# A change to a kernel

A Trainium2 kernel in raw Bass. Each change is traced through the code before it is run; then its result is given, and at the end why.

## The inputs

From the reference program:

~~~python
kernel_name = 'mk_xattn_ffn_d1_seqx_r8_42ee46'
~~~

The reference program's inputs, by name, type and shape:

~~~text
x: float32 [16, 100, 256]
ctx_2048: float32 [16, 1444, 256]
L0_xattn_Wq: float32 [256, 256]
L0_xattn_bq: float32 [256]
L0_xattn_Wkv: float32 [256, 512]
L0_xattn_bkv: float32 [512]
L0_xattn_Wp: float32 [256, 256]
L0_xattn_bp: float32 [256]
L0_ffn_Wr: float32 [256, 8]
L0_ffn_br: float32 [8]
L0_ffn_W1: float32 [256, 1024]
L0_ffn_b1: float32 [1024]
L0_ffn_W2: float32 [1024, 256]
L0_ffn_b2: float32 [256]
L0_ffn_A1: float32 [8, 16, 256]
L0_ffn_B1: float32 [8, 1024, 16]
L0_ffn_A2: float32 [8, 16, 1024]
L0_ffn_B2: float32 [8, 256, 16]
~~~

## The kernel

This version passes the check below. Parts that the changes do not touch are left out, as marked.

~~~python
from contextlib import ExitStack
import concourse.bass as bass
import numpy as np
from concourse import mybir
F32 = mybir.dt.float32
BF16 = mybir.dt.bfloat16
F16 = mybir.dt.float16
ALU = mybir.AluOpType
ACT = mybir.ActivationFunctionType
AX = mybir.AxisListType
RMAX = bass.bass_isa.ReduceOp.max
ds = bass.ds
P = 128
BATCH, SEQ, D = 16, 100, 256
H, HD = 16, 16
NQ = BATCH * SEQ
NK = 16 * 1444
E, R, FF = 8, 16, 1024
DC = D // P
FC = FF // P
LORA_SCALE = 2.0
EPS = 1e-5
QMAX = 127.0
PMAX = 255.0
SMIN = 1e-8
RNE = 12582912.0
HALF_RANGE = 1024.0
QT_TILES = 13
NQP = QT_TILES * P
XTILES = 16
TPS = 4
STEP = TPS * P
Q_STEPS = XTILES // TPS
K_STEPS = NK // STEP
STEPS = Q_STEPS + K_STEPS + 1
RING = 3
LOOP_AT = Q_STEPS + 1
LOOP_N = (STEPS - 1 - RING - LOOP_AT) // RING
BODIES = 12
CHUNKS = 2 * BODIES
CSTEP = 962
CSIZE = NK - (CHUNKS - 1) * CSTEP
CHALF = CSIZE // 2
JOBS = 2 * QT_TILES
BLOCKS, BODY_C = 4, 3
QB = NQ // BLOCKS
GROUPS, GT = 15, 4
BTILES = GROUPS * GT
TILES = BODY_C * BTILES + 1
LASTK = NK - P
DUP = BODY_C * BTILES * P - LASTK
YR = 5
LAG_SUM, LAG_PV = 2, 3
SINGLE = (2, 6, 10, 14)
JOBS_AT = [1 if s in SINGLE else 2 for s in range(GROUPS)]
SHARED = [g for g in range(GROUPS) if g + 2 not in SINGLE]
REGION = BTILES * P
REGIONS = [(0, REGION), (REGION, REGION), (2 * REGION, NK - 2 * REGION)]
KROWS = ((0, 0), (16, 0), (32, 0), (48, 1), (64, 1), (80, 2))
QROWS = ((0, 0), (16, 1), (32, 2), (48, 0), (64, 1), (80, 0))
NROW = 6 * HD
MROW = NROW + 3
ACT_TILES, POOL_TILES = slice(2, 3), slice(3, 4)
VCH = 20
VPARTS = GROUPS // 5
SLOTS_BLOCK = BODY_C * JOBS + 2
SLOTS_HEAD = BLOCKS * SLOTS_BLOCK + 2
assert sum(JOBS_AT) == JOBS and CSIZE % 2 == 0 and DUP == 64
assert Q_STEPS + 1 + RING * LOOP_N <= STEPS - 2
EPI_SLOT = 6
ITEMS = FC * E
BATCH_I = 8
AR, CR = 4, 16
R_STEPS = 8 + 2 * 9 + 1
class Step:
    def __init__(self, first, i=None):
        self.first, self.i = first, i
        self.n = first if i is None else first + RING * i
        self.r = first % RING
    def uses(self, since):
        u = (self.first - since) // RING + 1
        return u if self.i is None else u + self.i
    def __add__(self, k):
        return Step(self.first + k, self.i)
def prep_slots(eng, slot):
    for k in range(-1, LOOP_AT):
        slot(Step(k))
    with eng.Fori(0, LOOP_N) as i:
        for s in range(RING):
            slot(Step(LOOP_AT + s, i))
    for k in range(LOOP_AT + RING * LOOP_N, STEPS + 1):
        slot(Step(k))
def has(k, first=0):
    return k.i is not None or first <= k.first < STEPS
def build(nc, x, ctx, Wq, bq, Wkv, bkv, Wp, bp, Wr, br, W1, b1, W2, b2, A1, B1, A2, B2, out):
    stack = ExitStack()
    with stack:
        def sem(name):
            return stack.enter_context(nc.semaphore(name))
        def dram(name, shape, dt):
            return nc.dram_tensor(name, shape, dt, kind="Internal").ap()
        def tensors(st):
            return lambda name, shape, dt: st.enter_context(nc.sbuf_tensor(name, shape, dt))
        kT_d = dram("kT_parts", (3, D, NK), BF16)
        qT_d = dram("qT_parts", (3, D, XTILES * P), BF16)
        v32_d = dram("v_float", (TILES * P, D), F32)
        v_d = dram("v_int", (H * 9, P, VCH * HD), BF16)
        vx_d = dram("v_int_last", (H, P, HD), BF16)
        x_rows, ctx_rows = x.rearrange("b s d -> (b s) d"), ctx.rearrange("b s d -> (b s) d")
        psum = stack.enter_context(nc.psum_tensor("psum", [P, 8, 512], F32))
        sb = tensors(stack)
        identf = sb("identf", [P, P], F32)
        identb = sb("identb", [P, P], BF16)
        ones = sb("ones", [P, 1], F32)
        ones_x = sb("ones_x", [P, 1], F32)
        sel = sb("sel", [P, HD + 1], F32)
        vabs = sb("vabs", [P, D], F32)
        vscale = sb("vscale", [P, D], F32)
        vinv = sb("vinv", [P, D], F32)
        vmax = sb("vmax", [P, D], F32)
        O = sb("O", [SEQ, BLOCKS * H + 1, BLOCKS, HD], F32)
        with ExitStack() as st:
            sb = tensors(st)
            src = sb("src", [P, RING, TPS, D], F32)
            srcT = sb("srcT", [P, RING, DC, STEP], F32)
            kv = sb("kv", [P, RING, TPS, 2 * D], F32)
            kq = sb("kq", [P, RING, TPS * H, HD], F32)
            kscale = sb("kscale", [P, RING, TPS * H], F32)
# ... lines 129 to 137 left out
            xsq = sb("xsq", [P, QT_TILES, D], F32)
            stat = sb("stat", [P, 3, QT_TILES], F32)
        with ExitStack() as st:
            sb = tensors(st)
            K3 = sb("K3", [P, 2, NK], BF16)
            QT = sb("QT", [P, 3, NQP], BF16)
            mpart = sb("mpart", [P, QT_TILES, CHUNKS], F32)
            mx = sb("mx", [P, 3, QT_TILES], F32)
            m3 = sb("m3", [P, 3, QT_TILES], BF16)
            mT = sb("mT", [3 * QT_TILES, P], BF16)
            vwin = sb("vwin", [P, VPARTS, VCH, HD], BF16)
            vxw = sb("vxw", [P, HD], BF16)
            pv_s = sb("pv_s", [P, QB], F32)
# ... lines 151 to 212 left out
        src_turned, src_copied = sem("src_turned"), sem("src_copied")
        projected, biased = sem("projected"), sem("biased")
        abs_done, scale_done, inv_done, scaled, rounded_k, kprime = (
            sem("abs_done"), sem("scale_done"), sem("inv_done"), sem("scaled"), sem("rounded_k"), sem("kprime"))
        k_turned, part0, rest0, part1, part2 = sem("k_turned"), sem("part0"), sem("rest0"), sem("part1"), sem("part2")
        v_step_max, v_max = sem("v_step_max"), sem("v_max")
        k_stored = [sem(f"k_stored{r}") for r in range(RING)]
        v_stored = [sem(f"v_stored{r}") for r in range(RING)]
        v_absmax, v_scaled = sem("v_absmax"), sem("v_scaled")
        vin_in, vin_scaled, vo_ready, vo_stored = sem("vin_in"), sem("vin_scaled"), sem("vo_ready"), sem("vo_stored")
        vx_in, vx_scaled, vx_round, vx_zero, vx_stored = sem("vx_in"), sem("vx_scaled"), sem("vx_round"), sem("vx_zero"), sem("vx_stored")
        k_in = [sem(f"k_in{r}") for r in range(3)]
        q_in, m_in = sem("q_in"), sem("m_in")
        v_in = [sem(f"v_in{q}") for q in range(VPARTS)]
        vxw_in = sem("vxw_in")
        main_init, ones_ready, ring_init = sem("main_init"), sem("ones_ready"), sem("ring_init")
        s1_ready, s1_free = sem("s1_ready"), sem("s1_free")
        m_step, m3_ready, mt_copied = sem("m_step"), sem("m3_ready"), sem("mt_copied")
# ... lines 231 to 247 left out
        def wait_prep_stores(eng):
            for r in range(RING):
                last = Step(STEPS - 1 - (STEPS - 1 - r) % RING)
                eng.wait_ge(k_stored[r], 48 * last.uses(r))
                eng.wait_ge(v_stored[r], 16 * last.uses(Q_STEPS + (r - Q_STEPS) % RING))
        def kv_psum(j):
            return psum[:, 2 + j, :]
        ct_psum, kt_psum = psum[:, 0:2, :], psum[:, 6:8, :]
        def s1_buf(n):
            return psum[:, 2 * (n % 2):2 * (n % 2) + 2, :]
        def s2_bank(j):
            return psum[:, 4 + j % 2, 0:QB]
        PV, SUM = psum[:, 6, 0:QB], psum[:, 7, 0:QB]
        def block_of(h, b):
            return BLOCKS * h + b
        def groups_before(h, b, c):
            return BODY_C * GROUPS * block_of(h, b) + GROUPS * c
        def tiles_before(h, b, c):
            return TILES * block_of(h, b) + 1 + BTILES * c
        def body_of(h, b, c):
            return BODIES * h + BODY_C * b + c
        PRO_SLOTS = BODIES * JOBS + 2
        def s1_at(h, b, c, pass1):
            if pass1:
                return PRO_SLOTS + SLOTS_HEAD * h + SLOTS_BLOCK * b + JOBS * c
            return PRO_SLOTS + SLOTS_HEAD * (H - 1) + 2 * b
        def bodies(eng, body, head_start=lambda h, pass1: None):
            with eng.Fori(0, H - 1) as h:
                head_start(h, True)
                with eng.Fori(0, BLOCKS) as b:
                    body(h, b, 0, True)
                    with eng.Fori(1, BODY_C) as c:
                        body(h, b, c, True, later=True)
                body(h, None, None, True)
            head_start(H - 1, False)
            with eng.Fori(0, BLOCKS) as b:
                body(H - 1, b, 0, False)
                with eng.Fori(1, BODY_C) as c:
                    body(H - 1, b, c, False, later=True)
        FW = 16 * (10 + E + E * DC)
        T2 = psum[:, 4:6, 0:QB]
        def item(i):
            pair, e, f2 = i // (2 * E), i % (2 * E) // 2, i % 2
            return 2 * pair + f2, e, 2 * (pair % 2) + f2
# ... lines 292 to 398 left out
            def then(ins):
                nonlocal n
                n += 1
                ins.then_inc(r_step, 1)
                dve.wait_ge(r_step, n)
            def per_row(v):
                return v.unsqueeze(2).to_broadcast([SEQ, BATCH, E])
# ... lines 406 to 516 left out
            def t2_batch(b, k):
                pe.wait_ge(c_made, AR + ITEMS * b + BATCH_I * (k + 1))
                if k == 0:
                    pe.wait_ge(t2_copied, b)
                for f2 in range(2):
                    for g in range(4):
                        i = BATCH_I * k + 2 * g + f2
                        f, e, _ = item(i)
                        last = pe.matmul(psum[32 * g:32 * g + R, 4 + e // 4, 0:QB], a2T[:, f, e * R:(e + 1) * R],
                                         act_c[:, i % CR, :], start=(f == 0), stop=(f == FC - 1), skip_group_check=True)
                last.then_inc(t2_done_c, 1)
# ... lines 528 to 569 left out
        def _(sp):
# ... lines 571 to 577 left out
            def key_row(k):
                if k.i is None and k.first == STEPS - 1:
                    return NK - STEP
                return (k.n - Q_STEPS) * STEP
            def load(k):
                if not has(k, Q_STEPS):
                    return
                if k.i is not None or k.first >= Q_STEPS + RING:
                    sp.wait_ge(src_turned, k.n - RING + 1)
                sp.dma_start(src[:, k.r, :, :], ctx_rows[ds(key_row(k), STEP), :].rearrange("(t p) d -> p t d", p=P))\
                    .then_inc(src_in[k.r], 16)
            def store_v(k):
                if not has(k, Q_STEPS):
                    return
                sp.wait_ge(biased, TPS * (k.n + 1))
                if k.i is None and k.first == STEPS - 1:
                    sp.dma_start(v32_d[(TILES - 1) * P:TILES * P, :], kv[:, k.r, TPS - 1, D:2 * D])\
                        .then_inc(v_stored[k.r], 16)
                else:
                    sp.dma_start(v32_d[ds(key_row(k), STEP), :].rearrange("(t p) d -> p t d", p=P),
                                 kv[:, k.r, :, D:2 * D]).then_inc(v_stored[k.r], 16)
            def store_k(k):
                if not has(k):
                    return
                for i, made in enumerate((part0, part1, part2)):
                    sp.wait_ge(made, k.n + 1)
                    sp.sem_inc(sp_passed, 1)
                    new = 0
                    if k.i is None and k.first < Q_STEPS:
                        dst = qT_d[i, :, k.first * STEP:(k.first + 1) * STEP]
                    elif k.i is None and k.first == STEPS - 1:
                        new = STEP - NK % STEP
                        dst = kT_d[i, :, NK - STEP + new:NK]
                    else:
                        dst = kT_d[i, :, ds(key_row(k), STEP)]
                    sp.dma_start(dst.rearrange("(c p) n -> p c n", p=P), part[i][:, k.r, :, new:STEP])\
                        .then_inc(k_stored[k.r], 16)
            def slot(k):
                load(k + RING)
                store_v(k)
                store_k(k + -1)
            prep_slots(sp, slot)
            wait_prep_stores(sp)
            sp.wait_ge(k_turned, STEPS)
            sp.wait_ge(v_max, STEPS - Q_STEPS)
            def load_region(head, parity, r):
                at, size = REGIONS[r]
                for row, i in KROWS:
                    sp.dma_start(K3[row:row + HD, parity, at:at + size],
                                 kT_d[i, ds(head * HD, HD), at:at + size]).then_inc(k_in[r], 16)
            def load_q(head, ring):
                for row, i in QROWS:
                    sp.dma_start(QT[row:row + HD, ring, :], qT_d[i, ds(head * HD, HD), 0:NQP]).then_inc(q_in, 16)
            load_q(0, 0)
            for r in range(3):
                load_region(0, 0, r)
            sp.wait_ge(q_in, 96)
            load_q(1, 1)
            for r in range(3):
                sp.wait_ge(k_in[r], 96)
                load_region(1, 1, r)
            with sp.Fori(0, 9) as c:
                sp.wait_ge(vo_ready, c)
                sp.dma_start(vin[:], v32_d[ds(c * VCH * P, VCH * P), :].rearrange("(t p) d -> p t d", p=P))\
                    .then_inc(vin_in, 16)
                sp.wait_ge(vo_ready, c + 1)
                sp.dma_start(v_d.rearrange("(h c) p n -> c p h n", c=9)[ds(c, 1), :, :, :].rearrange("c p h n -> (c p) h n"),
                             vo[:].rearrange("p h t d -> p h (t d)")).then_inc(vo_stored, 16)
            sp.dma_start(vinx[:], v32_d[(TILES - 1) * P:TILES * P, :]).then_inc(vx_in, 16)
            sp.wait_ge(vx_zero, 1)
            sp.dma_start(vx_d.rearrange("h p d -> p h d"), vox[:]).then_inc(vx_stored, 16)
            sp.wait_ge(vx_stored, 16)
            sp.wait_ge(vo_stored, 16 * 9)
            for q in range(VPARTS):
                sp.dma_start(vwin[:, q, :, :].rearrange("p t d -> p (t d)"), v_d[q, :, :]).then_inc(v_in[q], 16)
            sp.dma_start(vxw[:], vx_d[0, :, :]).then_inc(vxw_in, 16)
            def next_values(h, b, c, last):
                carry = 0 if last else (BODY_C * b + c + 1) // BODIES
                for q in range(VPARTS):
                    sp.wait_ge(pv_done, YR + groups_before(h, b, c) + 5 * (q + 1))
                    sp.dma_start(vwin[:, q, :, :].rearrange("p t d -> p (t d)"),
                                 v_d[ds((h + carry) * 9 + 3 * ((c + 1) % BODY_C) + q, 1), :, :]
                                 .rearrange("a p n -> (a p) n")).then_inc(v_in[q], 16)
            def blocks(h, b, last, refill):
                head = (h if last else h + (b + 1) // BLOCKS)
                for c in range(BODY_C):
                    next_values(h, b, c, last)
                    if c == 0:
                        sp.wait_ge(pv_done_x, block_of(h, b) + 1)
                        sp.dma_start(vxw[:], vx_d[ds(head, 1), :, :].rearrange("a p n -> (a p) n"))\
                            .then_inc(vxw_in, 16)
                    if refill:
                        nxt = (h + 2) % H
                        load_region(nxt, h % 2, c)
            with sp.Fori(0, H - 1) as h:
                sp.wait_ge(q_in, 96 * (h + 2))
                load_q((h + 2) % H, (h + 2) % 3)
                with sp.Fori(0, BLOCKS - 1) as b:
                    blocks(h, b, False, False)
                blocks(h, BLOCKS - 1, False, True)
            with sp.Fori(0, BLOCKS) as b:
                blocks(H - 1, b, True, False)
            sp.wait_ge(s1_free, 2 + s1_at(H - 1, BLOCKS, 0, False) + 2)
            sp.dma_start(x1[:], x.rearrange("b s d -> s b d")).then_inc(x1_in, 16)
            sp.dma_start(wp[:], Wp.rearrange("(c p) n -> p c n", p=P)).then_inc(fw_in, 16)
            sp.dma_start(bp_r[:], bp.partition_broadcast(SEQ)).then_inc(fw_in, 16)
            sp.dma_start(wr[:], Wr.rearrange("(c p) n -> p c n", p=P)).then_inc(fw_in, 16)
            sp.dma_start(br_r[:], br.partition_broadcast(SEQ)).then_inc(fw_in, 16)
            sp.dma_start(w1[:], W1.rearrange("(c p) n -> p c n", p=P)).then_inc(fw_in, 16)
# ... lines 687 to 697 left out
            with sp.Fori(0, BLOCKS) as b:
                sp.wait_ge(block_done, b + 1)
                sp.dma_start(out.rearrange("b s d -> s b d")[:, ds(BLOCKS * b, BLOCKS), :], res[:]).then_inc(out_stored, 16)
            sp.wait_ge(out_stored, 16 * BLOCKS)
        @block.gpsimd
        def _(pool):
            pool.memset(identf[:], 0.0).then_inc(zeroed, 1)
            pool.memset(identb[:], 0.0).then_inc(zeroed, 1)
            pool.memset(sel[:], 0.0).then_inc(zeroed, 1)
            pool.memset(ones[:], 1.0).then_inc(zeroed, 1)
            pool.memset(ones_x[:], 1.0).then_inc(zeroed, 1)
            pool.memset(xn[:, QT_TILES:XTILES, :], 0.0).then_inc(zeroed, 1)
            pool.wait_ge(zeroed, 6)
            pool.memset(xn[NQ % P:P, QT_TILES - 1, :], 0.0).then_inc(zeroed, 1)
            pool.wait_ge(zeroed, 7)
            diag = dict(compare_op=ALU.not_equal, fill=1.0, base=0, pattern=[[-1, P]], channel_multiplier=1)
            pool.affine_select(out=identf[:], in_=identf[:], **diag).then_inc(ident_ready, 1)
            pool.affine_select(out=identb[:], in_=identb[:], **diag).then_inc(ident_ready, 1)
            for g in range(4):
                pool.affine_select(out=sel[:, 0:HD], in_=sel[:, 0:HD], compare_op=ALU.not_equal, fill=1.0,
                                   base=-32 * g, pattern=[[-1, HD]], channel_multiplier=1).then_inc(zeroed, 1)
                pool.wait_ge(zeroed, 8 + 2 * g)
                pool.affine_select(out=sel[:, HD:HD + 1], in_=sel[:, HD:HD + 1], compare_op=ALU.not_equal, fill=1.0,
                                   base=-32 * g, pattern=[[-1, 1]], channel_multiplier=1).then_inc(zeroed, 1)
                pool.wait_ge(zeroed, 9 + 2 * g)
            pool.memset(ones_x[0:DUP, :], 0.0).then_inc(ident_ready, 1)
            def slot(k):
                if has(k):
# ... lines 726 to 730 left out
                    for t in range(TPS):
                        last = pool.tensor_tensor(
                            out3[:, t, :, :], view[:, t, :, :],
                            kinv[:, k.r, t * H:(t + 1) * H].unsqueeze(2).to_broadcast([P, H, HD]), ALU.mult)
                    last.then_inc(scaled, 1)
                    pool.wait_ge(rounded_k, k.n + 1)
                    pool.tensor_tensor(kq[:, k.r, :, :], kq[:, k.r, :, :],
                                       kscale[:, k.r, :].unsqueeze(2).to_broadcast([P, TPS * H, HD]), ALU.mult)\
                        .then_inc(kprime, 1)
                j = k + -1
                if has(j):
                    pool.wait_ge(part1, j.n + 1)
                    if j.i is not None or j.first >= RING:
# ... lines 744 to 746 left out
            prep_slots(pool, slot)
            pool.wait_ge(v_max, STEPS - Q_STEPS)
            pool.partition_all_reduce(vabs[:], vmax[:], P, RMAX).then_inc(v_absmax, 1)
            pool.wait_ge(k_turned, STEPS)
            wait_prep_stores(pool)
            pool.wait_ge(v_scaled, 2)
# ... lines 753 to 756 left out
            pool.wait_ge(vx_in, 16)
            pool.tensor_tensor(vinx[:], vinx[:], vinv[:], ALU.mult).then_inc(vx_scaled, 1)
            pool.wait_ge(vx_round, 1)
            pool.memset(vox[0:DUP, :, :], 0.0).then_inc(vx_zero, 1)
            two_ones = float(np.array([0x3F803F80], np.uint32).view(np.float32)[0])
            for parity in range(2):
                pool.memset(K3[NROW:MROW, parity, :].bitcast(F32), two_ones).then_inc(ones_ready, 1)
            pool.wait_ge(vx_stored, 16)
            pool.wait_ge(vo_stored, 16 * 9)
# ... lines 766 to 793 left out
        def _(act):
# ... lines 795 to 798 left out
            act.mul(bq_r[:], bq_r[:], HD ** -0.5).then_inc(wq_scaled, 1)
            def slot(k):
                j = k + 1
                if has(j):
                    act.wait_ge(src_turned, j.n + 1)
                    if j.i is not None or j.first >= RING:
                        act.wait_ge(projected, TPS * (j.n - RING + 1))
                    act.activation(srcT[:, j.r, :, :], ct_psum, ACT.Copy).then_inc(src_copied, 1)
                j = k + -1
                if has(j):
                    act.wait_ge(k_turned, j.n + 1)
                    if j.i is not None or j.first >= RING:
                        act.wait_ge(k_stored[j.r], 48 * (j.uses(j.r) - 1))
                        act.wait_ge(part2, j.n - RING + 1)
                    act.activation(part[0][:, j.r, :, :], kt_psum, ACT.Copy).then_inc(part0, 1)
                    act.wait_ge(rest0, j.n + 1)
                    act.activation(part[1][:, j.r, :, :], rest[:, j.r, :, :], ACT.Copy).then_inc(part1, 1)
            prep_slots(act, slot)
            def mt_copy(head, at):
                act.wait_ge(s1_ready, at + 2)
                act.wait_ge(m_in, 16 * head)
                act.activation(mT[:], psum[0:3 * QT_TILES, 0, :].bitcast(BF16)[:, 0:P], ACT.Copy)\
                    .then_inc(mt_copied, 1)
                act.wait_ge(mt_copied, head + 1)
                act.sem_inc(s1_free, 2)
                act.dma_start(QT[NROW:MROW, head % 3, :].rearrange("r (t c) -> r t c", c=P), mT[:]).then_inc(m_in, 16)
            mt_copy(0, PRO_SLOTS - 2)
            act.wait_ge(vx_stored, 16)
# ... lines 827 to 831 left out
            def convert(before, g):
                act.wait_ge(halved, YR + g + 1 + before)
                tiles = xh[:, g % YR, ACT_TILES, :]
                act.activation(tiles.bitcast(BF16), tiles, ACT.Copy, bias=-HALF_RANGE).then_inc(conv_a, 1)
            def body(h, b, c, pass1, later=False):
                if b is None:
                    mt_copy(h + 1, s1_at(h, BLOCKS, 0, True))
# ... lines 839 to 869 left out
        def _(dve):
# ... lines 871 to 892 left out
            def slot(k):
                if has(k):
# ... lines 895 to 912 left out
                    dve.wait_ge(scale_done, k.n + 1)
                    dve.reciprocal(kinv[:, k.r, :], kscale[:, k.r, :]).then_inc(inv_done, 1)
                    if not query:
                        dve.wait_ge(v_max, k.n - Q_STEPS)
                        dve.tensor_reduce(vmax4[:], kv[:, k.r, :, D:2 * D].rearrange("p t d -> p d t"), AX.X,
                                          ALU.max, apply_absolute_value=True).then_inc(v_step_max, 1)
# ... lines 919 to 925 left out
                if has(k):
                    if not query:
                        dve.wait_ge(v_step_max, k.n - Q_STEPS + 1)
                        dve.tensor_tensor(vmax[:], vmax[:], vmax4[:], ALU.max).then_inc(v_max, 1)
                    dve.wait_ge(scaled, k.n + 1)
                    dve.tensor_scalar(kq[:, k.r, :, :], kq[:, k.r, :, :], RNE, -RNE, ALU.add, ALU.add)\
                        .then_inc(rounded_k, 1)
            prep_slots(dve, slot)
            dve.wait_ge(v_absmax, 1)
            dve.tensor_scalar(vscale[:], vabs[:], 1.0 / QMAX, SMIN, ALU.mult, ALU.max).then_inc(v_scaled, 1)
            dve.wait_ge(v_scaled, 1)
            dve.reciprocal(vinv[:], vscale[:]).then_inc(v_scaled, 1)
            dve.wait_ge(k_turned, STEPS)
            dve.memset(PV, 0.0).then_inc(main_init, 1)
            dve.memset(SUM, 1.0).then_inc(main_init, 1)
            wait_prep_stores(dve)
            def job(cp, t, j, at, n):
                dve.wait_ge(s1_ready, at + n + 1)
                dve.tensor_reduce(mpart[:, t, ds(2 * cp + j, 1)], s1_buf(n)[:, :, 0:CHALF], AX.XY, ALU.max)\
                    .then_inc(s1_free, 1)
            def maxima(head, at):
                dve.wait_ge(s1_free, 2 + at)
                steps = 5 * head
                dve.tensor_reduce(mx[:, 0, :], mpart[:], AX.X, ALU.max).then_inc(m_step, 1)
                dve.wait_ge(m_step, steps + 1)
                dve.tensor_scalar(mx[:, 1, :], mx[:, 0, :], -1.0, float(np.log(PMAX)), ALU.mult, ALU.add)\
                    .then_inc(m_step, 1)
                dve.wait_ge(m_step, steps + 2)
                dve.wait_ge(mt_copied, head)
                dve.tensor_copy(m3[:, 0, :], mx[:, 1, :]).then_inc(m_step, 1)
                dve.wait_ge(m_step, steps + 3)
                dve.tensor_tensor(mx[:, 2, :], mx[:, 1, :], m3[:, 0, :], ALU.subtract).then_inc(m_step, 1)
                dve.wait_ge(m_step, steps + 4)
                dve.tensor_copy(m3[:, 1, :], mx[:, 2, :]).then_inc(m_step, 1)
                dve.wait_ge(m_step, steps + 5)
                dve.tensor_tensor(m3[:, 2, :], mx[:, 2, :], m3[:, 1, :], ALU.subtract).then_inc(m3_ready, 1)
            with dve.Fori(0, 9) as cp:
                for n in range(JOBS):
                    job(cp, n % QT_TILES, n // QT_TILES, JOBS * cp, n)
                dve.wait_ge(vin_scaled, cp + 1)
                dve.wait_ge(vo_stored, 16 * cp)
                dve.tensor_scalar(vo[:].rearrange("p h t d -> p t h d"), vin[:].rearrange("p t (h d) -> p t h d", h=H),
                                  RNE, -RNE, ALU.add, ALU.add).then_inc(vo_ready, 1)
            dve.wait_ge(vx_scaled, 1)
            dve.tensor_scalar(vox[:].rearrange("p h d -> p (h d)"), vinx[:], RNE, -RNE, ALU.add, ALU.add)\
# ... lines 971 to 975 left out
            def outputs(B, at, n):
                dve.wait_ge(s1_ready, at + n + 2)
                view = s1_buf(n)[0:SEQ, 0, 0:32 * BLOCKS].rearrange("p (s k) -> p s k", k=32)
                dve.reciprocal(rsum[:], view[:, :, HD]).then_inc(rsum_done, 1)
                dve.wait_ge(rsum_done, B + 1)
                dve.tensor_tensor(O[:, ds(B, 1), :, :].rearrange("p a s d -> p (a s) d"), view[:, :, 0:HD],
                                  rsum[:].unsqueeze(2).to_broadcast([SEQ, BLOCKS, HD]), ALU.mult).then_inc(s1_free, 2)
            def convert(before, g):
                dve.wait_ge(halved, YR + g + 1 + before)
                tiles = xh[:, g % YR, 0:2 if g % GROUPS in SHARED else GT, :]
                dve.tensor_scalar(tiles.bitcast(BF16), tiles, -HALF_RANGE, None, ALU.add).then_inc(conv_v, 1)
            def body(h, b, c, pass1, later=False):
                if b is None:
# ... lines 989 to 1014 left out
        def _(pe):
# ... lines 1016 to 1020 left out
            def slot(k):
# ... lines 1022 to 1033 left out
                if has(k):
                    query = k.i is None and k.first < Q_STEPS
                    width = D if query else 2 * D
                    pe.wait_ge(src_copied, k.n + 1)
                    for t in range(TPS):
                        if k.i is not None or k.first >= 1:
                            pe.wait_ge(biased, TPS * (k.n - 1) + t + 1)
                        for c in range(DC):
                            w = wq[:, c, :] if query else wkv[:, c, :]
# ... lines 1043 to 1050 left out
                    for c in range(DC):
                        for t in range(TPS):
                            rows = kq[:, j.r, t * H + c * H // DC:t * H + (c + 1) * H // DC, :].rearrange("p h d -> p (h d)")
                            last = pe.transpose(kt_psum[:, c, t * P:(t + 1) * P], rows, identf[:])
                    last.then_inc(k_turned, 1)
            prep_slots(pe, slot)
            def job(head, cp, t, j, at, n):
                pe.wait_ge(s1_free, at + n + 1)
                for k in range(2):
                    last = pe.matmul(s1_buf(n)[:, k, 0:CHALF], QT[0:NROW, head % 3, t * P:(t + 1) * P],
                                     K3[0:NROW, head % 2, ds((2 * cp + j) * CSTEP + k * CHALF, CHALF)],
                                     start=True, stop=True)
                last.then_inc(s1_ready, 1)
            def maxima(head, at):
                pe.wait_ge(m3_ready, head + 1)
                pe.wait_ge(s1_free, at + 2)
                pe.transpose(psum[0:3 * QT_TILES, 0, :].bitcast(BF16)[:, 0:P], m3[:].rearrange("p a t -> p (a t)"),
                             identb[:]).then_inc(s1_ready, 2)
            pe.wait_ge(main_init, 2)
            pe.wait_ge(q_in, 96)
            pe.wait_ge(k_in[0], 96)
            pe.wait_ge(k_in[1], 96)
            pe.wait_ge(k_in[2], 96)
            pe.wait_ge(src_copied, STEPS)
            pe.wait_ge(biased, TPS * STEPS)
            pe.wait_ge(rest0, STEPS)
            pe.sem_inc(s1_free, 2)
            pe.sem_inc(exp_done, 2)
            pe.sem_inc(summed, YR - LAG_SUM)
            pe.sem_inc(halved, YR)
            pe.sem_inc(pv_done, YR - LAG_PV)
            pe.sem_inc(conv_v, LAG_PV - 2)
            pe.sem_inc(conv_a, len(SHARED) - 2)
            pe.sem_inc(conv_p, len(SHARED))
            with pe.Fori(0, BODIES) as cp:
                for n in range(JOBS):
                    job(0, cp, n % QT_TILES, n // QT_TILES, JOBS * cp, n)
            maxima(0, PRO_SLOTS - 2)
            pe.wait_ge(ones_ready, 2)
            pe.wait_ge(ring_init, 2)
            pe.wait_ge(v_in[VPARTS - 1], 16)
            def turn_out(B, at, n):
                pe.wait_ge(evicted, 2 * (B + 1))
                pe.wait_ge(s1_free, at + n + 1)
                for s in range(BLOCKS):
                    pe.matmul(s1_buf(n)[0:SEQ, 0, 32 * s:32 * s + HD], pv_s[:, s * SEQ:(s + 1) * SEQ], sel[:, 0:HD],
                              start=True, stop=True, skip_group_check=True)
                    last = pe.matmul(s1_buf(n)[0:SEQ, 0, 32 * s + HD:32 * s + HD + 1], sum_s[:, s * SEQ:(s + 1) * SEQ],
                                     sel[:, HD:HD + 1], start=True, stop=True, skip_group_check=True)
                last.then_inc(s1_ready, 2)
            def sum_group(T, g, start):
                if g >= 0:
                    pe.wait_ge(exp_done, 2 + T + GT * (g + 1))
                for j in range(GT):
                    last = pe.matmul(SUM[32 * j:32 * j + 1, :], ones[:], y[:, g % YR, j, :],
                                     start=(start and j > 0), stop=True, skip_group_check=True)
                last.then_inc(summed, 1)
            def value_group(before, g, start):
                if g >= 0 and g % 5 == 0:
                    pe.wait_ge(v_in[g // 5], 16 * (before + 1))
                pe.wait_ge(conv_v, LAG_PV + g + 1 + GROUPS * before)
                if g % GROUPS in SHARED:
                    count = SHARED.index(g % GROUPS) + 1 + len(SHARED) * (before + (1 if g >= 0 else 0))
# ... lines 1114 to 1120 left out
            def body(h, b, c, pass1, later=False):
# ... lines 1122 to 1127 left out
                T = tiles_before(h, b, c)
                queries = QT[0:MROW, h % 3, ds(b * QB, QB)]
                done = extra = 0
                def score_tile(s, j):
                    if s < GROUPS:
                        t = GT * s + j
                        pe.wait_ge(exp_done, T + t + 1)
                        pe.matmul(s2_bank(j), K3[0:MROW, h % 2, ds(c * REGION + t * P, P)], queries,
                                  start=True, stop=True).then_inc(s2_ready, 1)
                def next_jobs(count):
                    nonlocal done
                    for _ in range(count if pass1 else 0):
                        job(h + 1, BODY_C * b + c, done % QT_TILES, done // QT_TILES, at, done + extra)
                        done += 1
                for s in range(GROUPS):
                    if s == GROUPS // 2 and pass1 and not later:
                        pe.wait_ge(k_in[1], 96 * (h + 2))
                        pe.wait_ge(k_in[2], 96 * (h + 2))
                    if s == 0 and not later:
                        pe.wait_ge(exp_done, T + 1)
                        pe.matmul(s2_bank(1), K3[0:MROW, h % 2, LASTK:NK], queries, start=True, stop=True)\
                            .then_inc(s2_ready, 1)
                    score_tile(s, 0)
                    g = s - LAG_SUM
# ... lines 1152 to 1176 left out
                    next_jobs(JOBS_AT[s] - 1)
                    if not later and s == EPI_SLOT:
                        turn_out(block_of(h, b), at, done)
                        extra = 2
            def head_start(h, pass1):
                pe.wait_ge(m_in, 16 * (h + 1))
                pe.wait_ge(k_in[1], 96 * (h + 1))
                pe.wait_ge(k_in[2], 96 * (h + 1))
                if pass1:
                    pe.wait_ge(q_in, 96 * (h + 2))
                    pe.wait_ge(k_in[0], 96 * (h + 2))
                else:
                    pe.wait_ge(k_in[0], 96 * (h + 1))
                pe.sem_inc(pe_passed, 1)
            bodies(pe, body, head_start)
            pe.wait_ge(exp_done, 2 + tiles_before(H, 0, 0) - 1)
            for g in range(-LAG_SUM, 0):
                sum_group(0, g, False)
            for g in range(-LAG_PV, 0):
# ... lines 1196 to 1198 left out
_INS = ['x', 'ctx_2048', 'L0_xattn_Wq', 'L0_xattn_bq', 'L0_xattn_Wkv', 'L0_xattn_bkv', 'L0_xattn_Wp', 'L0_xattn_bp',
        'L0_ffn_Wr', 'L0_ffn_br', 'L0_ffn_W1', 'L0_ffn_b1', 'L0_ffn_W2', 'L0_ffn_b2', 'L0_ffn_A1', 'L0_ffn_B1',
        'L0_ffn_A2', 'L0_ffn_B2']
_OUTS = [((16, 100, 256), 'float32')]
def kernel(**inputs):
# ... lines 1204 to 1209 left out
    for name in _INS:
        a = _np.ascontiguousarray(inputs[name])
        arrays[f"in_{name}_dram"] = a
        args.append(nc.dram_tensor(f"in_{name}_dram", a.shape, _mybir.dt.from_np(a.dtype), kind="ExternalInput").ap())
    for i, (shape, dtype) in enumerate(_OUTS):
        dt = _mybir.dt.from_np(_np.dtype(dtype))
        args.append(nc.dram_tensor(f"out_{i}_dram", shape, dt, kind="ExternalOutput").ap())
# ... lines 1217 to 1221 left out
~~~

## The check

Each version is built for the chip and then run in the instruction-level simulator with its race detector on. The run must end, and the outputs must be finite and agree with the reference within bounds. A version can fail by a data race, a semaphore race, a deadlock, NaN or inf, wrong values, a read of memory that it has not written, or a refusal by the build. The simulator fills memory that was never written with NaN and refuses most reads of bytes that still belong to an earlier tile.

## Change 1, to the kernel above

~~~diff
--- before.py
+++ after.py
@@ -60,6 +60,9 @@
 QROWS = ((0, 0), (16, 1), (32, 2), (48, 0), (64, 1), (80, 0))
 NROW = 6 * HD
 MROW = NROW + 3
+SROWS = (0, 16, 32, 64, 80, 96)
+HALVES = ((0, 48), (64, 112))
+QS_PARTS = ((0, 7), (7, QT_TILES))
 ACT_TILES, POOL_TILES = slice(2, 3), slice(3, 4)
 VCH = 20
 VPARTS = GROUPS // 5
@@ -103,6 +106,7 @@
             return lambda name, shape, dt: st.enter_context(nc.sbuf_tensor(name, shape, dt))
         kT_d = dram("kT_parts", (3, D, NK), BF16)
         qT_d = dram("qT_parts", (3, D, XTILES * P), BF16)
+        qi_d = dram("q_int", (D, NQP), BF16)
         v32_d = dram("v_float", (TILES * P, D), F32)
         v_d = dram("v_int", (H * 9, P, VCH * HD), BF16)
         vx_d = dram("v_int_last", (H, P, HD), BF16)
@@ -118,6 +122,9 @@
         vscale = sb("vscale", [P, D], F32)
         vinv = sb("vinv", [P, D], F32)
         vmax = sb("vmax", [P, D], F32)
+        qint = sb("qint", [P, QT_TILES, D], BF16)
+        qintT = sb("qintT", [P, DC, NQP], BF16)
+        qstep = sb("qstep", [P, H, XTILES], F32)
         O = sb("O", [SEQ, BLOCKS * H + 1, BLOCKS, HD], F32)
         with ExitStack() as st:
             sb = tensors(st)
@@ -141,6 +148,8 @@
             sb = tensors(st)
             K3 = sb("K3", [P, 2, NK], BF16)
             QT = sb("QT", [P, 3, NQP], BF16)
+            QS = sb("QS", [P, NQP], BF16)
+            K1 = sb("K1", [P, 2, 512], BF16)
             mpart = sb("mpart", [P, QT_TILES, CHUNKS], F32)
             mx = sb("mx", [P, 3, QT_TILES], F32)
             m3 = sb("m3", [P, 3, QT_TILES], BF16)
@@ -221,6 +230,9 @@
         v_absmax, v_scaled = sem("v_absmax"), sem("v_scaled")
         vin_in, vin_scaled, vo_ready, vo_stored = sem("vin_in"), sem("vin_scaled"), sem("vo_ready"), sem("vo_stored")
         vx_in, vx_scaled, vx_round, vx_zero, vx_stored = sem("vx_in"), sem("vx_scaled"), sem("vx_round"), sem("vx_zero"), sem("vx_stored")
+        qi_kept, qs_kept, qi_turned, qi_copied, qi_stored = (
+            sem("qi_kept"), sem("qs_kept"), sem("qi_turned"), sem("qi_copied"), sem("qi_stored"))
+        k1_in, qs_in = [sem(f"k1_in{j}") for j in range(2)], [sem(f"qs_in{j}") for j in range(2)]
         k_in = [sem(f"k_in{r}") for r in range(3)]
         q_in, m_in = sem("q_in"), sem("m_in")
         v_in = [sem(f"v_in{q}") for q in range(VPARTS)]
@@ -253,6 +265,8 @@
         def kv_psum(j):
             return psum[:, 2 + j, :]
         ct_psum, kt_psum = psum[:, 0:2, :], psum[:, 6:8, :]
+        def qi_psum(c):
+            return psum[:, 2 * c:2 * c + 2, :].rearrange("p a n -> p (a n)").bitcast(BF16)
         def s1_buf(n):
             return psum[:, 2 * (n % 2):2 * (n % 2) + 2, :]
         def s2_bank(j):
@@ -617,7 +631,10 @@
                 store_v(k)
                 store_k(k + -1)
             prep_slots(sp, slot)
+            sp.wait_ge(qi_copied, DC)
+            sp.dma_start(qi_d.rearrange("(c p) n -> p c n", p=P), qintT[:]).then_inc(qi_stored, 16)
             wait_prep_stores(sp)
+            sp.wait_ge(qi_stored, 16)
             sp.wait_ge(k_turned, STEPS)
             sp.wait_ge(v_max, STEPS - Q_STEPS)
             def load_region(head, parity, r):
@@ -628,6 +645,21 @@
             def load_q(head, ring):
                 for row, i in QROWS:
                     sp.dma_start(QT[row:row + HD, ring, :], qT_d[i, ds(head * HD, HD), 0:NQP]).then_inc(q_in, 16)
+            def load_qs(head, piece):
+                first, end = QS_PARTS[piece]
+                for row in SROWS:
+                    sp.dma_start(QS[row:row + HD, first * P:end * P], qi_d[ds(head * HD, HD), first * P:end * P])\
+                        .then_inc(qs_in[piece], 16)
+            def load_k1(head, cp, j):
+                for k, (top, end) in enumerate(HALVES):
+                    keys = ds((2 * cp + j) * CSTEP + k * CHALF, CHALF)
+                    sp.dma_start(K1[top:end, j, 0:CHALF], kT_d[:, ds(head * HD, HD), keys]).then_inc(k1_in[j], 16)
+            def after_job(slot):
+                sp.wait_ge(s1_ready, slot + 1)
+            for piece in range(2):
+                load_qs(0, piece)
+            for j in range(2):
+                load_k1(0, 0, j)
             load_q(0, 0)
             for r in range(3):
                 load_region(0, 0, r)
@@ -640,20 +672,48 @@
                 sp.wait_ge(vo_ready, c)
                 sp.dma_start(vin[:], v32_d[ds(c * VCH * P, VCH * P), :].rearrange("(t p) d -> p t d", p=P))\
                     .then_inc(vin_in, 16)
+                after_job(JOBS * c + QT_TILES - 1)
+                load_k1(0, c + 1, 0)
+                after_job(JOBS * c + JOBS - 1)
+                load_k1(0, c + 1, 1)
                 sp.wait_ge(vo_ready, c + 1)
                 sp.dma_start(v_d.rearrange("(h c) p n -> c p h n", c=9)[ds(c, 1), :, :, :].rearrange("c p h n -> (c p) h n"),
                              vo[:].rearrange("p h t d -> p h (t d)")).then_inc(vo_stored, 16)
             sp.dma_start(vinx[:], v32_d[(TILES - 1) * P:TILES * P, :]).then_inc(vx_in, 16)
             sp.wait_ge(vx_zero, 1)
             sp.dma_start(vx_d.rearrange("h p d -> p h d"), vox[:]).then_inc(vx_stored, 16)
+            for c in range(9, BODIES):
+                after_job(JOBS * c + QT_TILES - 1)
+                load_k1((c + 1) // BODIES, (c + 1) % BODIES, 0)
+                if c == BODIES - 1:
+                    after_job(JOBS * c + QT_TILES + QS_PARTS[0][1] - 1)
+                    load_qs(1, 0)
+                after_job(JOBS * c + JOBS - 1)
+                load_k1((c + 1) // BODIES, (c + 1) % BODIES, 1)
+                if c == BODIES - 1:
+                    load_qs(1, 1)
             sp.wait_ge(vx_stored, 16)
             sp.wait_ge(vo_stored, 16 * 9)
             for q in range(VPARTS):
                 sp.dma_start(vwin[:, q, :, :].rearrange("p t d -> p (t d)"), v_d[q, :, :]).then_inc(v_in[q], 16)
             sp.dma_start(vxw[:], vx_d[0, :, :]).then_inc(vxw_in, 16)
-            def next_values(h, b, c, last):
+            def next_values(h, b, c, last, head_end):
                 carry = 0 if last else (BODY_C * b + c + 1) // BODIES
+                base = s1_at(h, b, c, True) + 2
+                nxt = BODY_C * b + c + 1
+                head = h + 1 + nxt // BODIES
                 for q in range(VPARTS):
+                    if not last and q == 0:
+                        after_job(base + QT_TILES - 1)
+                        load_k1(head % H, nxt % BODIES, 0)
+                    if not last and q == 1 and head_end:
+                        after_job(base + QT_TILES + QS_PARTS[0][1] - 1)
+                        load_qs((h + 2) % H, 0)
+                    if not last and q == 2:
+                        after_job(base + JOBS - 1)
+                        load_k1(head % H, nxt % BODIES, 1)
+                        if head_end:
+                            load_qs((h + 2) % H, 1)
                     sp.wait_ge(pv_done, YR + groups_before(h, b, c) + 5 * (q + 1))
                     sp.dma_start(vwin[:, q, :, :].rearrange("p t d -> p (t d)"),
                                  v_d[ds((h + carry) * 9 + 3 * ((c + 1) % BODY_C) + q, 1), :, :]
@@ -661,7 +721,7 @@
             def blocks(h, b, last, refill):
                 head = (h if last else h + (b + 1) // BLOCKS)
                 for c in range(BODY_C):
-                    next_values(h, b, c, last)
+                    next_values(h, b, c, last, refill and c == BODY_C - 1)
                     if c == 0:
                         sp.wait_ge(pv_done_x, block_of(h, b) + 1)
                         sp.dma_start(vxw[:], vx_d[ds(head, 1), :, :].rearrange("a p n -> (a p) n"))\
@@ -677,6 +737,10 @@
                 blocks(h, BLOCKS - 1, False, True)
             with sp.Fori(0, BLOCKS) as b:
                 blocks(H - 1, b, True, False)
+            for j in range(2):
+                sp.wait_ge(k1_in[j], 32 * (BODIES * H + 1))
+            for piece in range(2):
+                sp.wait_ge(qs_in[piece], 96 * (H + 1))
             sp.wait_ge(s1_free, 2 + s1_at(H - 1, BLOCKS, 0, False) + 2)
             sp.dma_start(x1[:], x.rearrange("b s d -> s b d")).then_inc(x1_in, 16)
             sp.dma_start(wp[:], Wp.rearrange("(c p) n -> p c n", p=P)).then_inc(fw_in, 16)
@@ -734,6 +798,8 @@
                             kinv[:, k.r, t * H:(t + 1) * H].unsqueeze(2).to_broadcast([P, H, HD]), ALU.mult)
                     last.then_inc(scaled, 1)
                     pool.wait_ge(rounded_k, k.n + 1)
+                    if k.i is None and k.first < Q_STEPS:
+                        pool.wait_ge(qi_kept, k.first + 1)
                     pool.tensor_tensor(kq[:, k.r, :, :], kq[:, k.r, :, :],
                                        kscale[:, k.r, :].unsqueeze(2).to_broadcast([P, TPS * H, HD]), ALU.mult)\
                         .then_inc(kprime, 1)
@@ -814,6 +880,9 @@
                     act.wait_ge(rest0, j.n + 1)
                     act.activation(part[1][:, j.r, :, :], rest[:, j.r, :, :], ACT.Copy).then_inc(part1, 1)
             prep_slots(act, slot)
+            act.wait_ge(qi_turned, 1)
+            for c in range(DC):
+                act.activation(qintT[:, c, :], qi_psum(c)[:, 0:NQP], ACT.Copy).then_inc(qi_copied, 1)
             def mt_copy(head, at):
                 act.wait_ge(s1_ready, at + 2)
                 act.wait_ge(m_in, 16 * head)
@@ -930,6 +999,14 @@
                     dve.wait_ge(scaled, k.n + 1)
                     dve.tensor_scalar(kq[:, k.r, :, :], kq[:, k.r, :, :], RNE, -RNE, ALU.add, ALU.add)\
                         .then_inc(rounded_k, 1)
+                    if query:
+                        dve.tensor_scalar(qstep[:, :, TPS * k.first:TPS * (k.first + 1)],
+                                          kscale[:, k.r, :].rearrange("p (t h) -> p h t", t=TPS), -1.0, None, ALU.mult)\
+                            .then_inc(qs_kept, 1)
+                        n = min(TPS, QT_TILES - TPS * k.first)
+                        dve.wait_ge(rounded_k, k.n + 1)
+                        dve.tensor_copy(qint[:, TPS * k.first:TPS * k.first + n, :].rearrange("p t d -> p (t d)"),
+                                        kq[:, k.r, 0:n * H, :].rearrange("p h d -> p (h d)")).then_inc(qi_kept, 1)
             prep_slots(dve, slot)
             dve.wait_ge(v_absmax, 1)
             dve.tensor_scalar(vscale[:], vabs[:], 1.0 / QMAX, SMIN, ALU.mult, ALU.max).then_inc(v_scaled, 1)
@@ -945,19 +1022,21 @@
                     .then_inc(s1_free, 1)
             def maxima(head, at):
                 dve.wait_ge(s1_free, 2 + at)
-                steps = 5 * head
+                steps = 6 * head
                 dve.tensor_reduce(mx[:, 0, :], mpart[:], AX.X, ALU.max).then_inc(m_step, 1)
                 dve.wait_ge(m_step, steps + 1)
-                dve.tensor_scalar(mx[:, 1, :], mx[:, 0, :], -1.0, float(np.log(PMAX)), ALU.mult, ALU.add)\
-                    .then_inc(m_step, 1)
+                dve.tensor_tensor(mx[:, 2, :], mx[:, 0, :],
+                                  qstep[:, ds(head, 1), 0:QT_TILES].rearrange("p a t -> p (a t)"), ALU.mult).then_inc(m_step, 1)
                 dve.wait_ge(m_step, steps + 2)
+                dve.tensor_scalar(mx[:, 1, :], mx[:, 2, :], float(np.log(PMAX)), None, ALU.add).then_inc(m_step, 1)
+                dve.wait_ge(m_step, steps + 3)
                 dve.wait_ge(mt_copied, head)
                 dve.tensor_copy(m3[:, 0, :], mx[:, 1, :]).then_inc(m_step, 1)
-                dve.wait_ge(m_step, steps + 3)
+                dve.wait_ge(m_step, steps + 4)
                 dve.tensor_tensor(mx[:, 2, :], mx[:, 1, :], m3[:, 0, :], ALU.subtract).then_inc(m_step, 1)
-                dve.wait_ge(m_step, steps + 4)
+                dve.wait_ge(m_step, steps + 5)
                 dve.tensor_copy(m3[:, 1, :], mx[:, 2, :]).then_inc(m_step, 1)
-                dve.wait_ge(m_step, steps + 5)
+                dve.wait_ge(m_step, steps + 6)
                 dve.tensor_tensor(m3[:, 2, :], mx[:, 2, :], m3[:, 1, :], ALU.subtract).then_inc(m3_ready, 1)
             with dve.Fori(0, 9) as cp:
                 for n in range(JOBS):
@@ -1054,11 +1133,23 @@
                             last = pe.transpose(kt_psum[:, c, t * P:(t + 1) * P], rows, identf[:])
                     last.then_inc(k_turned, 1)
             prep_slots(pe, slot)
-            def job(head, cp, t, j, at, n):
+            pe.wait_ge(src_copied, STEPS)
+            pe.wait_ge(biased, TPS * STEPS)
+            pe.wait_ge(qi_kept, Q_STEPS)
+            for c in range(DC):
+                for t in range(QT_TILES):
+                    last = pe.transpose(qi_psum(c)[:, t * P:(t + 1) * P], qint[:, t, c * P:(c + 1) * P], identb[:])
+            last.then_inc(qi_turned, 1)
+            def job(head, cp, t, j, at, n, first=False):
+                if t == 0:
+                    pe.wait_ge(k1_in[j], 32 * (BODIES * head + cp + 1))
+                for piece in range(2):
+                    if first and j == 0 and t == QS_PARTS[piece][0]:
+                        pe.wait_ge(qs_in[piece], 96 * (head + 1))
                 pe.wait_ge(s1_free, at + n + 1)
                 for k in range(2):
-                    last = pe.matmul(s1_buf(n)[:, k, 0:CHALF], QT[0:NROW, head % 3, t * P:(t + 1) * P],
-                                     K3[0:NROW, head % 2, ds((2 * cp + j) * CSTEP + k * CHALF, CHALF)],
+                    top, end = HALVES[k]
+                    last = pe.matmul(s1_buf(n)[:, k, 0:CHALF], QS[top:end, t * P:(t + 1) * P], K1[top:end, j, 0:CHALF],
                                      start=True, stop=True)
                 last.then_inc(s1_ready, 1)
             def maxima(head, at):
@@ -1067,10 +1158,6 @@
                 pe.transpose(psum[0:3 * QT_TILES, 0, :].bitcast(BF16)[:, 0:P], m3[:].rearrange("p a t -> p (a t)"),
                              identb[:]).then_inc(s1_ready, 2)
             pe.wait_ge(main_init, 2)
-            pe.wait_ge(q_in, 96)
-            pe.wait_ge(k_in[0], 96)
-            pe.wait_ge(k_in[1], 96)
-            pe.wait_ge(k_in[2], 96)
             pe.wait_ge(src_copied, STEPS)
             pe.wait_ge(biased, TPS * STEPS)
             pe.wait_ge(rest0, STEPS)
@@ -1084,7 +1171,7 @@
             pe.sem_inc(conv_p, len(SHARED))
             with pe.Fori(0, BODIES) as cp:
                 for n in range(JOBS):
-                    job(0, cp, n % QT_TILES, n // QT_TILES, JOBS * cp, n)
+                    job(0, cp, n % QT_TILES, n // QT_TILES, JOBS * cp, n, first=True)
             maxima(0, PRO_SLOTS - 2)
             pe.wait_ge(ones_ready, 2)
             pe.wait_ge(ring_init, 2)
@@ -1137,12 +1224,9 @@
                 def next_jobs(count):
                     nonlocal done
                     for _ in range(count if pass1 else 0):
-                        job(h + 1, BODY_C * b + c, done % QT_TILES, done // QT_TILES, at, done + extra)
+                        job(h + 1, BODY_C * b + c, done % QT_TILES, done // QT_TILES, at, done + extra, not later)
                         done += 1
                 for s in range(GROUPS):
-                    if s == GROUPS // 2 and pass1 and not later:
-                        pe.wait_ge(k_in[1], 96 * (h + 2))
-                        pe.wait_ge(k_in[2], 96 * (h + 2))
                     if s == 0 and not later:
                         pe.wait_ge(exp_done, T + 1)
                         pe.matmul(s2_bank(1), K3[0:MROW, h % 2, LASTK:NK], queries, start=True, stop=True)\
@@ -1180,13 +1264,9 @@
                         extra = 2
             def head_start(h, pass1):
                 pe.wait_ge(m_in, 16 * (h + 1))
-                pe.wait_ge(k_in[1], 96 * (h + 1))
-                pe.wait_ge(k_in[2], 96 * (h + 1))
-                if pass1:
-                    pe.wait_ge(q_in, 96 * (h + 2))
-                    pe.wait_ge(k_in[0], 96 * (h + 2))
-                else:
-                    pe.wait_ge(k_in[0], 96 * (h + 1))
+                pe.wait_ge(q_in, 96 * (h + 1))
+                for r in range(3):
+                    pe.wait_ge(k_in[r], 96 * (h + 1))
                 pe.sem_inc(pe_passed, 1)
             bodies(pe, body, head_start)
             pe.wait_ge(exp_done, 2 + tiles_before(H, 0, 0) - 1)
~~~

### Trace

1. The hunks in order.
 - Constants: `SROWS`, `HALVES`, `QS_PARTS`.
 - DRAM `qi_d`. SBUF `qint`, `qintT`, `qstep` in the outer stack; `QS`, `K1` in the second inner stack.
 - Semaphores `qi_kept`, `qs_kept`, `qi_turned`, `qi_copied`, `qi_stored`, `k1_in[2]`, `qs_in[2]`. View `qi_psum(c)` over banks 0-1 and 2-3.
 - SP: store of `qintT`; `load_qs`, `load_k1`, `after_job` in the prologue and in `next_values`; closing waits.
 - Pool: wait on `qi_kept`. ACT: two copies of `qi_psum`. DVE: `qstep`, `qint`, and six `m_step` per head.
 - PE: 26 transposes; `job` on `QS`/`K1`; initial waits on `q_in`, `k_in` removed; mid-body waits `k_in[1]`, `k_in[2]` at `96 * (h + 2)` removed; `head_start` now waits `q_in` and every `k_in[r]` at `96 * (h + 1)`.

2. Shapes. CSIZE = 23104 - 23*962 = 978, CHALF = 489, within the 512 columns of `K1`. The last key window is 23*962 + 489 + 489 = 23104 = NK, in bounds. `kT_d[:, ds(head * HD, HD), keys]` is 3x16x489 against 48x489; the element counts match, and the kept code already copies `mT` [39,128] into a [3,13,128] view. `SROWS` fill 0-47 and 64-111, exactly the rows that `HALVES` reads. The matmul operands start at partitions 0 and 64, multiples of 32, with equal row ranges for both operands.

3. Can the two row tiles of a job meet in one PSUM bank? Half k writes `s1_buf(n)[:, k, ...]`, so row tile 0 always goes to an even bank and row tile 64 to an odd one. The page on PSUM warns of different row tiles in one bank; these two do not share one.

4. Values of the new scores. `qint` holds rounded integers, exact in bf16, and the 48 rows sum all three key parts. `qstep` is minus the query scale, so `mx[:, 2, :]` becomes -scale*max and the next line adds log(PMAX), which matches the old formula. Step k.first = 3 keeps n = min(4, 13-12) = 1 tile. Tiles 0-12 are all filled.

5. Is `kq` multiplied by its scale before `qint` copies it? Pool's `pool.wait_ge(qi_kept, k.first + 1)` holds it, and DVE needs only its own `rounded_k` to reach the copy. `qs_kept` has no waiter, but the same engine's later `qi_kept` follows it, and ScalarE/VectorE queues are strict FIFO by the Trainium skill's PSUM page.

6. `mx[:, 2, :]` is now written before `dve.wait_ge(mt_copied, head)`. Does the previous head's last subtract still read it? The preceding `dve.wait_ge(s1_free, 2 + at)` includes the two that ACT adds after the previous `mt_copied`, which follows PE's transpose and `m3_ready`. The read is finished. Six increments per head match `steps = 6 * head`.

7. Transposes into `qi_psum`: 256 B each, eight per 2 KiB bank, so t = 0..7 fall in the first bank and 8..12 in the second, with none crossing. Banks 0-1 are free after `src_copied` STEPS and banks 2-3 after `biased` TPS*STEPS. Do the first jobs overwrite them while ACT still copies? The first job waits `k1_in[0]` at 32, and SP loads `K1` only after `sp.wait_ge(qi_copied, DC)`. Ordered.

8. `K1` reuse. Prologue c = 0: `after_job(12)` waits s1_ready 13, the end of the thirteen j = 0 jobs; `after_job(25)` waits 26. In a main body with c = 0, JOBS_AT through s = 6 is 2+2+1+2+2+2+1 = 12 jobs, then `turn_out` adds 2, so job 13 brings s1_ready to at+15; SP waits base+13 = at+2+13. Equal. Bodies c = 1, 2 start two slots later, as base has it. Job 20 is j = 1, t = 6, so piece 0 of `QS` is free there.

9. Counts. `k1_in[j]`: 1 initial + 12 prologue + 15*12 = 193 loads, 32 each; SP's end wait is 32*(192+1). `qs_in`: 1+1+15 = 17 loads against 96*(H+1). PE for head h+1, cp = 3b+c waits 32*(12(h+1)+cp+1), which the load issued one body earlier supplies. Each next load is issued after an s1_ready that follows PE's wait, so no increment of a later load can meet that wait.

10. Deadlock of SP against PE? In `next_values` q = 0 waits for job 13 (s = 7) and pv_done +5, q = 1 at a head's end (`head_end`) for job 20 (s = 11), q = 2 for job 26 (s = 14). The next body's first needs, `k1_in[0]` and `v_in[0]`, are issued in q = 0. pv_done +15 comes in the next body without anything from q = 2. No cycle appears.

11. The removed waits. Who now confirms the `K3` loads of head h+1? Before the change, PE in head h waited `k_in[0]` at 96*(h+2) in `head_start`, and `k_in[1]`, `k_in[2]` at 96*(h+2) by s = 7 of the c = 0 body. SP's refill for head h+2 comes only in block 3, behind pv_done counts that follow those waits. Thus every earlier load had been seen to finish before a further one could raise the same semaphore.

12. With real numbers after the change. SP issues head 0 on `k_in[r]` (96), waits 96, then issues head 1 (toward 192). In h = 0, `head_start(0)` waits only 96. In block 3 SP runs `load_region(nxt, h % 2, c)` with nxt = 2, raising the same `k_in[c]` toward 288. Between them SP waits s1_ready, pv_done, pv_done_x and q_in, none of which depends on head 1's `K3`: the jobs for head 1 now read `K1`. So head 2's six DMAs can be in flight beside head 1's six.

13. `head_start(1)` then waits `pe.wait_ge(k_in[r], 96 * (h + 1))` = 192. For region 0, increments from head 2's DMAs (parity 0) can fill in for unfinished ones of head 1 (parity 1). Does issue order on SP save it? The Trainium skill's DMA page says completion is not FIFO per issuing engine, and that two in-flight DMAs sharing a semaphore can satisfy a wait before the earlier has landed. It does not.

14. Might another wait close it? `blocks`, `load_region` and the SP head loop are printed whole, without a `k_in` wait. Some lines of `body` and of pool are left out; the diff adds none there, and old waits there are unseen. `q_in` is different: SP itself waits 96*(h+2) before each `load_q`, so head_start's new `q_in` wait is sound. The same `k_in` pattern repeats each head: at head 7 the wait is 768 while loads up to head 8 (864) are issued; at head 15 it is 1536 while the dummy load of head 0 can add to it.

15. `K3` overwrites: head h+2's region c goes out after pv_done of body c in block 3, whose score tiles are read by then; the last tile LASTK is read at c = 0, before region 2. That side is ordered. Space: the additions are about 19 KiB and the total cannot be formed from the printed lines.

16. Weighing. The new data path is consistent in shapes, values and counts, and no deadlock is visible. The fault is the `k_in` wait at 96*(h+1), reachable by increments of two heads' loads since the 96*(h+2) waits went away. It is a fault in ordering on every schedule, although head 1's data will probably have landed in time, so the values would likely be right. First met at the refill in head 0 or at `head_start(1)`, it is expected to be reported as a semaphore race; a data race on `K3` is its secondary form.

Verdict before the run: it fails with a semaphore race (chance of passing: 14 in 100).

### Result

The version passed the check. It also gave the right result on a Trainium2 chip.

## Why change 1 passed

A near version failed with a semaphore race:

~~~text
SemaphoreRace: The program ends on core 0 but no engine of the core is ordered after these semaphore increments. Wait for each on core 0 before the program ends (a plain Pool drain also waits for Pool's own DMAs):
  semaphore $153 k1_in0: SP (I-1062) (incremented it to 6160), SP (I-1067) (incremented it to 6176)
  semaphore $154 k1_in1: SP (I-1108) (incremented it to 6160), SP (I-1113) (incremented it to 6176)
~~~

From that version to this one:

~~~diff
--- before.py
+++ after.py
@@ -738,4 +738,8 @@
             with sp.Fori(0, BLOCKS) as b:
                 blocks(H - 1, b, True, False)
+            for j in range(2):
+                sp.wait_ge(k1_in[j], 32 * (BODIES * H + 1))
+            for piece in range(2):
+                sp.wait_ge(qs_in[piece], 96 * (H + 1))
             sp.wait_ge(s1_free, 2 + s1_at(H - 1, BLOCKS, 0, False) + 2)
             sp.dma_start(x1[:], x.rearrange("b s d -> s b d")).then_inc(x1_in, 16)
~~~

The place nearest to breaking is `k_in`: `head_start` now waits only `96 * (h + 1)`, while loads for head h+2 raise the same semaphores. Other DMAs of the SP queue keep it sound. After `load_region(1, 1, r)` SP issues `vin`, `vinx` and later `vwin` loads over 128 partitions. By the Trainium skill's DMA page such a transfer runs on all 16 engines, and its increment lands only after every earlier write of that engine. Pool waits `vx_in` and PE waits `v_in`; SP passes `vo_stored` and then `pv_done` before any refill. Head 1's `k_in` is therefore at 192 first. Each later head has `vwin` loads between two refills of a region.

The near run shows the limit. The last `load_k1` (193rd for each `j`, 32 * 193 = 6176) serves no job, so nothing waited for it, and the message names 6160 and 6176 on `k1_in`. The added `sp.wait_ge(k1_in[j], 32 * (BODIES * H + 1))` orders those. Its source has 3 as slowest dimension, which gives 3 engines. The message did not name `qs_in`, though its last loads had no printed wait either; likely the checker credits a later `vwin` load to a load on the same 16 engines, but not to the 3-engine load, though by the page those 3 are among the 16; no run shows why. Adding the `k1_in` waits alone: not run.

The trace in hindsight. Step 13 went wrong: "Does issue order on SP save it? ... It does not." It took "completion is not FIFO per issuing engine" as the whole rule. That warning concerns a later DMA on fewer engines; the same passage says a strongly ordered increment lands after every earlier write of its engine. `load_region` moves 16 partitions and `vwin` 128, so both use all 16 engines, and a full count on the later one covers the earlier one. Issue order alone would not do: two refills in flight together could fill in for each other, and it is the waited load between them that rules this out.

Step 12 shared the error: it said that none of SP's waits depends on head 1's `K3`. `pv_done` does, through `pe.wait_ge(v_in[g // 5], 16 * (before + 1))`, and so did `vo_stored`, the count of SP's own later 128-partition stores, which the step left out of its list. Step 14 searched only for a `k_in` wait and step 16 carried the finding on, with "on every schedule" unsupported. Steps 2 to 10 hold as printed, and step 9's 193 loads match the message's 6176, though it did not say that the end waits were what prevented a semaphore race.

To carry over. When a change removes a DMA semaphore wait, look for a later waited DMA of the same issuing engine that runs on the same set of SDMA engines, and count those engines from both access patterns. A load narrowed to fewer engines, and a last prefetch that no consumer uses, need their own wait checked.
